# A change to a kernel

A Trainium2 kernel in raw Bass. Each change is traced through the code before it is run; then its result is given, and at the end why.

## The inputs

From the reference program:

~~~python
kernel_name = 'mk_adj_resnorm_d2_adj_r2_c2de1d'
~~~

The reference program's inputs, by name, type and shape:

~~~text
x: float32 [128, 64, 512]
adj: float32 [64, 64]
L0_gnn_W_lang: float32 [512, 512]
L0_gnn_W_grav: float32 [512, 512]
L0_gnn_W_V: float32 [512, 512]
L0_gnn_W_O: float32 [512, 512]
L0_gnn_gate_logit: float32 []
L0_gnn_log_sigma: float32 []
L1_gnn_bias: float32 [512]
~~~

## The kernel

This version passes the check below. Lines that stand in the diff are not repeated here, as marked.

~~~python
from contextlib import ExitStack
import concourse.bass as bass
from concourse import mybir
GRAPHS, NODES, DIM = 128, 64, 512
PART = 128
TOKENS = GRAPHS * NODES
BLOCK = 512
NB = TOKENS // BLOCK
TPB = BLOCK // PART
DC = DIM // PART
TRI = DC * (DC + 1) // 2
FILLS = 2 * DC + TPB
RING = 4
EPS = 1e-8
LN_EPS = 1e-5
(SUM_A, SUM_B, DIAG, SQ, SQ_MAX, GRAV_ROWS, DIAG_R, COS_ROWS, DIST, COS, A_LANG, A_GRAV, DEG,
 DEG_MAX, DEG_INV, FACTOR, SCALED, K_A, K_B) = range(1, 20)
ATTN_STEPS = 19
def tri(i, j):
    return (i * DC - i * (i - 1) // 2 + (j - i)) * PART
def build(nc, x, xT, adj, w_lang, w_grav, w_v, w_oT, gate, log_sigma, bias, consts, out):
    fp32, fp32r = mybir.dt.float32, mybir.dt.float32r
    ALU, ACT, AX = mybir.AluOpType, mybir.ActivationFunctionType, mybir.AxisListType
    x_blk = x.rearrange("(s t p) d -> s p t d", t=TPB, p=PART)
    out_blk = out.rearrange("(s t p) d -> s p t d", t=TPB, p=PART)
    with ExitStack() as ctx:
        def sb(name, shape, dt=fp32):
            return ctx.enter_context(nc.sbuf_tensor(name, shape, dt))
        def sem(name):
            return ctx.enter_context(nc.semaphore(name))
        h = sb("h", [PART, TPB, DIM])
        hT = sb("hT", [PART, DC, BLOCK])
        hT_hi = [sb(f"hT_hi{p}", [PART, DC, BLOCK], fp32r) for p in range(2)]
# ... lines 34 to 41 stand in the diff
        MT_lo = sb("MT_lo", [PART, DC, DIM], fp32r)
        PT = sb("PT", [PART, TPB, 2, PART])
        S = sb("S", [PART, 2, TPB, NODES])
        D = sb("D", [PART, 2, TPB, NODES])
        K = sb("K", [PART, TPB, PART])
        KT_hi = sb("KT_hi", [PART, TPB, PART], fp32r)
        KT_lo = sb("KT_lo", [PART, TPB, PART], fp32r)
        r = sb("r", [PART, TPB, DIM])
# ... lines 50 to 55 stand in the diff
        cst = sb("cst", [PART, 2 * PART + NODES])
        ident = cst[:, 0:PART]
        same = cst[:, PART:2 * PART]
        eye = cst[:, 2 * PART:2 * PART + NODES]
        adj2 = sb("adj2", [PART, NODES])
        mask = sb("mask", [PART, NODES])
        bias_b = sb("bias_b", [PART, DIM])
        scal = sb("scal", [PART, 2])
        gain = sb("gain", [PART, 2, TPB])
        wtmp = sb("wtmp", [PART, 4])
        neg_c = sb("neg_c", [PART, 1])
        sq = sb("sq", [PART, 2, TPB])
        rq = sb("rq", [PART, TPB])
        rn = sb("rn", [PART, TPB])
        deg = sb("deg", [PART, 2, TPB])
        minus_half = sb("minus_half", [PART, TPB])
        minus_one = sb("minus_one", [PART, TPB])
        ln_eps = sb("ln_eps", [PART, TPB])
        st = [sb(f"st{n}", [PART, TPB, 6]) for n in range(2)]
        mv = [sb(f"mv{n}", [PART, TPB, 2]) for n in range(2)]
        var_e = [sb(f"var_e{n}", [PART, TPB]) for n in range(2)]
        rstd = [sb(f"rstd{n}", [PART, TPB]) for n in range(2)]
        neg_m = [sb(f"neg_m{n}", [PART, TPB]) for n in range(2)]
        shift = [sb(f"shift{n}", [PART, TPB]) for n in range(2)]
        ring = [ctx.enter_context(nc.psum_tensor(f"ring{b}", [PART, BLOCK], fp32))
                for b in range(RING)]
        lowp = ctx.enter_context(nc.psum_tensor("lowp", [PART, TPB, 2, PART], fp32))
# ... lines 83 to 91 stand in the diff
        out_stored = sem("out_stored")
        w_hi_ready = sem("w_hi_ready")
        w_lo_ready = sem("w_lo_ready")
        act_setup = sem("act_setup")
        dve_setup = sem("dve_setup")
        pool_setup = sem("pool_setup")
        hT_hi_ready = sem("hT_hi_ready")
        hT_lo_ready = sem("hT_lo_ready")
        proj_filled = sem("proj_filled")
        proj_hi = sem("proj_hi")
        proj_lo = sem("proj_lo")
        gram_filled = sem("gram_filled")
        gram_taken = sem("gram_taken")
        pt_filled = sem("pt_filled")
        attn_step = sem("attn_step")
        rnorm_ready = sem("rnorm_ready")
        bcast_filled = sem("bcast_filled")
        exp_ready = sem("exp_ready")
        kt_filled = sem("kt_filled")
        kt_hi_ready = sem("kt_hi_ready")
        kt_lo_ready = sem("kt_lo_ready")
        ky_filled = sem("ky_filled")
        ky_taken = sem("ky_taken")
        stat = [sem(f"stat{n}") for n in range(2)]
        ln_step = [sem(f"ln_step{n}") for n in range(2)]
        h1_ready = sem("h1_ready")
        h1_lo_ready = sem("h1_lo_ready")
        mix_filled = sem("mix_filled")
# ... lines 120 to 125 stand in the diff
        def live(s, back):
            return not isinstance(s, int) or 0 <= s - back < NB
        def pipeline(eng, iteration):
            iteration(0, 0)
            iteration(1, 1)
            with eng.Fori(1, NB // 2 - 1) as i:
                iteration(2 * i, 0)
                iteration(2 * i + 1, 1)
            for s in range(NB - 2, NB + 2):
                iteration(s, s % 2)
# ... lines 136 to 145 stand in the diff
                sp.dma_start(adj2[g * NODES:(g + 1) * NODES, :], adj).then_inc(small_loaded, 16)
# ... lines 147 to 155 stand in the diff
                if live(s, -2):
                    sp.wait_ge(hT_lo_ready, s + 2)
                    sp.dma_start(hT[:, :, :], xT[s + 2]).then_inc(hT_loaded, 16)
                if live(s, 2):
                    sp.wait_ge(out_ready, TPB * (s - 1))
                    sp.dma_start(out_blk[s - 2], o[:, :, :]).then_inc(out_stored, 16)
                if live(s, 0):
                    if isinstance(s, int) and s == 0:
                        sp.wait_ge(w_lo_ready, 3 * DC)
                    else:
                        sp.wait_ge(ky_taken, TPB * s)
                    sp.dma_start(h[:, :, :], x_blk[s]).then_inc(h_loaded, 16)
            pipeline(sp, iteration)
# ... lines 169 to 184 stand in the diff
                    for k in range(DC):
                        sl = slice(i * PART, (i + 1) * PART)
                        terms.append((UT_hi[:, k, w, sl], UT_lo[:, k, w, sl],
                                      UT_hi[:, k, w, i * PART:], UT_lo[:, k, w, i * PART:]))
                    if i == 0:
                        pe.wait_ge(w_lo_ready, DC * (w + 1))
                    three_pass(ring[fill % RING][:, 0:DIM - i * PART], terms, proj_filled)
                    fill += 1
            pe.wait_ge(w_lo_ready, 4 * DC)
            for i in range(DC):
# ... lines 195 to 201 stand in the diff
                n = w * DC + j
                ge(pe, proj_lo, FILLS * (s + 1) + n - RING + 1)
                three_pass(ring[n % RING][:, :],
                           [(U_hi[w][:, tri(i, j):tri(i, j) + PART], U_lo[w][:, tri(i, j):tri(i, j) + PART],
                             hT_hi[p][:, i, :], hT_lo[p][:, i, :]) for i in range(j + 1)], proj_filled)
            def value_tile(s, p, t):
                n = 2 * DC + t
                ge(pe, proj_lo, FILLS * (s + 1) + n - RING + 1)
                sl = slice(t * PART, (t + 1) * PART)
# ... lines 211 to 285 stand in the diff
            split_weight(0)
            split_weight(1)
            split_weight(2)
            split_hT(0, 0)
            split_weight(3)
            act.wait_ge(small_loaded, 16 * SMALL_LOADS)
            act.activation(wtmp[:, 0:1], scal[:, 0:1], ACT.Exp, scale=-1.0).then_inc(act_setup, 1)
            act.activation(wtmp[:, 1:2], scal[:, 1:2], ACT.Exp, scale=-2.0).then_inc(act_setup, 1)
            fill = 0
            for w in range(2):
                for i in range(DC):
                    act.wait_ge(proj_filled, fill + 1)
                    act.activation(U_hi[w][:, tri(i, i):tri(i, i) + PART], ring[fill % RING][:, 0:PART],
                                   ACT.Copy, scale=0.5).then_inc(act_setup, 1)
                    if i < DC - 1:
                        act.activation(U_hi[w][:, tri(i, i) + PART:tri(i, i) + (DC - i) * PART],
                                       ring[fill % RING][:, PART:DIM - i * PART], ACT.Copy)\
                            .then_inc(act_setup, 1)
                    fill += 1
            for i in range(DC):
                act.wait_ge(proj_filled, fill + 1)
                act.activation(MT_hi[:, i, :], ring[fill % RING][:, :], ACT.Copy).then_inc(act_setup, 1)
                fill += 1
# ... lines 309 to 364 stand in the diff
            split_weight(2)
            dve.wait_ge(small_loaded, 16 * SMALL_LOADS)
            dve.wait_ge(pool_setup, 3)
            dve.tensor_tensor(mask[:, :], adj2[:, :], eye, ALU.mult).then_inc(dve_setup, 1)
            dve.wait_ge(dve_setup, 1)
            dve.tensor_tensor(mask[:, :], adj2[:, :], mask[:, :], ALU.subtract).then_inc(dve_setup, 1)
            dve.tensor_tensor(adj2[:, :], adj2[:, :], adj2[:, :], ALU.mult).then_inc(dve_setup, 1)
            dve.wait_ge(dve_setup, 3)
            for g in range(2):
                rows = slice(g * NODES, (g + 1) * NODES)
                dve.tensor_tensor(W1[rows, rows], adj2[rows, :], cst[rows, 2 * PART:2 * PART + NODES],
                                  ALU.add).then_inc(dve_setup, 1)
            dve.wait_ge(dve_setup, 5)
            dve.tensor_copy(W1_hi[:, :], W1[:, :]).then_inc(dve_setup, 1)
            dve.wait_ge(dve_setup, 6)
            dve.tensor_tensor(W1_lo[:, :], W1[:, :], W1_hi[:, :].bitcast(fp32), ALU.subtract)\
                .then_inc(dve_setup, 1)
            split_weight(3)
            dve.wait_ge(act_setup, 2)
            dve.tensor_scalar(neg_c[:, :], wtmp[:, 1:2], -0.5, None, ALU.mult).then_inc(dve_setup, 1)
            dve.tensor_scalar(wtmp[:, 2:3], wtmp[:, 0:1], 1.0, None, ALU.add).then_inc(dve_setup, 1)
            dve.wait_ge(dve_setup, 9)
            dve.reciprocal(wtmp[:, 3:4], wtmp[:, 2:3]).then_inc(dve_setup, 1)
            dve.wait_ge(dve_setup, 10)
            dve.tensor_copy(gain[:, 0, :], wtmp[:, 3:4].to_broadcast([PART, TPB])).then_inc(dve_setup, 1)
            dve.wait_ge(dve_setup, 11)
            dve.tensor_scalar(gain[:, 1, :], gain[:, 0, :], -1.0, 1.0, ALU.mult, ALU.add)\
                .then_inc(dve_setup, 1)
            fill, taken = 0, 2
            for w in range(2):
                for i in range(DC):
                    taken += 1 + (i < DC - 1)
                    dve.wait_ge(act_setup, taken)
                    diag = slice(tri(i, i), tri(i, i) + PART)
                    last = dve.scalar_tensor_tensor(U_lo[w][:, diag], ring[fill % RING][:, 0:PART], 0.5,
                                                    U_hi[w][:, diag].bitcast(fp32), ALU.mult, ALU.subtract)
                    if i < DC - 1:
                        rest = slice(tri(i, i) + PART, tri(i, i) + (DC - i) * PART)
                        last = dve.tensor_tensor(U_lo[w][:, rest], ring[fill % RING][:, PART:DIM - i * PART],
                                                 U_hi[w][:, rest].bitcast(fp32), ALU.subtract)
                    last.then_inc(proj_lo, 1)
                    fill += 1
            for i in range(DC):
                taken += 1
                dve.wait_ge(act_setup, taken)
                dve.tensor_tensor(MT_lo[:, i, :], ring[fill % RING][:, :], MT_hi[:, i, :].bitcast(fp32),
                                  ALU.subtract).then_inc(proj_lo, 1)
                fill += 1
            def take_lo(s, n, dst, hi):
                dve.wait_ge(proj_hi, FILLS * s + n + 1)
                dve.tensor_tensor(dst, ring[n % RING][:, :], hi.bitcast(fp32), ALU.subtract)\
                    .then_inc(proj_lo, 1)
            eye_b = eye.unsqueeze(1).to_broadcast([PART, 2 * TPB, NODES])
            eye_t = eye.unsqueeze(1).to_broadcast([PART, TPB, NODES])
            mask_t = mask[:, :].unsqueeze(1).to_broadcast([PART, TPB, NODES])
            def over_cols(v):
                return v.unsqueeze(2).to_broadcast([PART, v.shape[1], NODES])
            S_all = S[:, :, :, :].rearrange("p w t n -> p (w t) n")
            D_all = D[:, :, :, :].rearrange("p w t n -> p (w t) n")
            sq_all = sq[:, :, :].rearrange("p w t -> p (w t)")
            deg_all = deg[:, :, :].rearrange("p w t -> p (w t)")
# ... lines 426 to 536 stand in the diff
            pool.memset(W1[:, :], 0.0).then_inc(pool_setup, 1)
            pool.memset(K[:, :, :], 0.0).then_inc(pool_setup, 1)
            pool.memset(minus_half[:, :], -0.5).then_inc(pool_setup, 1)
            pool.memset(minus_one[:, :], -1.0).then_inc(pool_setup, 1)
            pool.memset(ln_eps[:, :], LN_EPS).then_inc(pool_setup, 1)
            pool.wait_ge(pool_setup, 5)
            def split_hT(k, p):
                pool.wait_ge(hT_hi_ready, k + 1)
                pool.tensor_tensor(hT_lo[p][:, :, :], hT[:, :, :], hT_hi[p][:, :, :].bitcast(fp32),
                                   ALU.subtract).then_inc(hT_lo_ready, 1)
            def norm_factors(n, k):
                pool.wait_ge(stat[n], 2 * TPB * (k + 1))
                pool.tensor_tensor(var_e[n][:, :], mv[n][:, :, 1], ln_eps[:, :], ALU.add)\
                    .then_inc(ln_step[n], 1)
                pool.tensor_tensor(neg_m[n][:, :], mv[n][:, :, 0], minus_one[:, :], ALU.mult)\
                    .then_inc(ln_step[n], 1)
                pool.wait_ge(ln_step[n], 4 * k + 2)
                pool.tensor_tensor(rstd[n][:, :], var_e[n][:, :], minus_half[:, :], ALU.pow)\
                    .then_inc(ln_step[n], 1)
                pool.wait_ge(ln_step[n], 4 * k + 3)
# ... lines 557 to 582 stand in the diff
           L0_gnn_log_sigma, L1_gnn_bias):
    import numpy as np
    import concourse.bacc as bacc
    from concourse.bass_utils import run_bass_kernel_spmd
    x = np.ascontiguousarray(x).reshape(TOKENS, DIM)
    same = np.zeros((PART, PART), np.float32)
    for g in range(PART // NODES):
        same[g * NODES:(g + 1) * NODES, g * NODES:(g + 1) * NODES] = 1.0
    arrays = {
        "x": x,
        "xT": np.ascontiguousarray(x.reshape(NB, BLOCK, DC, PART).transpose(0, 3, 2, 1)),
        "adj": np.ascontiguousarray(adj),
        "w_lang": np.ascontiguousarray(L0_gnn_W_lang),
        "w_grav": np.ascontiguousarray(L0_gnn_W_grav),
        "w_v": np.ascontiguousarray(L0_gnn_W_V),
        "w_oT": np.ascontiguousarray(np.asarray(L0_gnn_W_O).T),
        "gate": np.asarray(L0_gnn_gate_logit).reshape(1, 1),
        "log_sigma": np.asarray(L0_gnn_log_sigma).reshape(1, 1),
        "bias": np.ascontiguousarray(L1_gnn_bias).reshape(1, DIM),
        "consts": np.concatenate(
            [np.eye(PART, dtype=np.float32), same,
             np.concatenate([np.eye(NODES, dtype=np.float32)] * (PART // NODES))], axis=1),
    }
    nc = bacc.Bacc("TRN2", target_bir_lowering=False, num_devices=1)
    aps = {n: nc.dram_tensor(n, a.shape, mybir.dt.from_np(a.dtype), kind="ExternalInput").ap()
           for n, a in arrays.items()}
    aps["out"] = nc.dram_tensor("out", (TOKENS, DIM), mybir.dt.float32, kind="ExternalOutput").ap()
    build(nc, **aps)
    res = run_bass_kernel_spmd(nc, [arrays], core_ids=[0])
    return res.results[0]["out"].reshape(GRAPHS, NODES, DIM)
~~~

## The check

Each version is built for the chip and then run in the instruction-level simulator with its race detector on. The run must end, and the outputs must be finite and agree with the reference within bounds. A version can fail by a data race, a semaphore race, a deadlock, NaN or inf, wrong values, a read of memory that it has not written, or a refusal by the build. The simulator fills memory that was never written with NaN and refuses most reads of bytes that still belong to an earlier tile.

## Change 1, to the kernel above

~~~diff
--- before.py
+++ after.py
@@ -34,8 +34,8 @@
         hT_lo = [sb(f"hT_lo{p}", [PART, DC, BLOCK], fp32r) for p in range(2)]
         UT_hi = sb("UT_hi", [PART, DC, 2, BLOCK], fp32r)
         UT_lo = sb("UT_lo", [PART, DC, 2, BLOCK], fp32r)
-        y_hi = [sb(f"y_hi{p}", [PART, TPB, DIM], fp32r) for p in range(2)]
-        y_lo = [sb(f"y_lo{p}", [PART, TPB, DIM], fp32r) for p in range(2)]
+        y_hi = sb("y_hi", [PART, TPB, DIM], fp32r)
+        y_lo = sb("y_lo", [PART, TPB, DIM], fp32r)
         U_hi = [sb(f"U_hi{w}", [PART, TRI * PART], fp32r) for w in range(2)]
         U_lo = [sb(f"U_lo{w}", [PART, TRI * PART], fp32r) for w in range(2)]
         MT_hi = sb("MT_hi", [PART, DC, DIM], fp32r)
@@ -50,6 +50,7 @@
         h1_hi = sb("h1_hi", [PART, TPB, DIM], fp32r)
         h1_lo = sb("h1_lo", [PART, TPB, DIM], fp32r)
         o = sb("o", [PART, TPB, DIM])
+        w_stage = sb("w_stage", [PART, DC, DIM])
         W1 = sb("W1", [PART, PART])
         W1_hi = sb("W1_hi", [PART, PART], fp32r)
         W1_lo = sb("W1_lo", [PART, PART], fp32r)
@@ -83,9 +84,10 @@
         highp = ctx.enter_context(nc.psum_tensor("highp", [PART, TPB, 2, PART], fp32))
         low2 = lowp[:, :, :, :].rearrange("p (b t) w n -> p b (t w n)", b=2)
         high2 = highp[:, :, :, :].rearrange("p (b t) w n -> p b (t w n)", b=2)
-        bcast = high2[:, 0, :].rearrange("p (w t n) -> p w t n", w=2, t=TPB)
+        bcast = low2[:, 0, :].rearrange("p (w t n) -> p w t n", w=2, t=TPB)
+        mix_bank = [low2[:, 1, :], high2[:, 0, :], high2[:, 1, :], low2[:, 1, :]]
         KTp = high2[:, 1, :].rearrange("p (t n) -> p t n", t=TPB)
-        w_loaded = [sem(f"w_loaded{n}") for n in range(4)]
+        w_loaded = [sem(f"w_loaded{n}") for n in range(4 * DC)]
         small_loaded = sem("small_loaded")
         hT_loaded = sem("hT_loaded")
         h_loaded = sem("h_loaded")
@@ -120,6 +122,9 @@
         mix_taken = sem("mix_taken")
         out_ready = sem("out_ready")
         SMALL_LOADS = 6
+        w_raw = [r, o, h, w_stage]
+        w_hi = [UT_hi[:, :, 0, :], UT_hi[:, :, 1, :], y_hi[:, :, :], h1_hi[:, :, :]]
+        w_lo = [UT_lo[:, :, 0, :], UT_lo[:, :, 1, :], y_lo[:, :, :], h1_lo[:, :, :]]
         def ge(eng, semaphore, value):
             if not isinstance(value, int) or value > 0:
                 eng.wait_ge(semaphore, value)
@@ -136,10 +141,14 @@
         block = ctx.enter_context(nc.Block())
         @block.sync
         def _(sp):
-            stage = [r, o, h, r]
-            for n, w in enumerate([w_lang, w_grav, w_v]):
-                sp.dma_start(stage[n][:, :, :], w.rearrange("(c p) d -> p c d", p=PART))\
-                    .then_inc(w_loaded[n], 16)
+            def load_weight(n, w):
+                for c in range(DC):
+                    sp.dma_start(w_raw[n][:, c, :], w[c * PART:(c + 1) * PART, :])\
+                        .then_inc(w_loaded[n * DC + c], 16)
+            load_weight(0, w_lang)
+            load_weight(1, w_grav)
+            load_weight(2, w_v)
+            load_weight(3, w_oT)
             sp.dma_start(hT[:, :, :], xT[0]).then_inc(hT_loaded, 16)
             sp.dma_start(cst[:, :], consts).then_inc(small_loaded, 16)
             for g in range(2):
@@ -147,9 +156,6 @@
             sp.dma_start(bias_b[:, :], bias.to_broadcast([PART, DIM])).then_inc(small_loaded, 16)
             sp.dma_start(scal[:, 0:1], gate.to_broadcast([PART, 1])).then_inc(small_loaded, 16)
             sp.dma_start(scal[:, 1:2], log_sigma.to_broadcast([PART, 1])).then_inc(small_loaded, 16)
-            sp.wait_ge(w_lo_ready, DC)
-            sp.dma_start(r[:, :, :], w_oT.rearrange("(c p) d -> p c d", p=PART))\
-                .then_inc(w_loaded[3], 16)
             sp.wait_ge(hT_lo_ready, 1)
             sp.dma_start(hT[:, :, :], xT[1]).then_inc(hT_loaded, 16)
             def iteration(s, p):
@@ -169,16 +175,25 @@
             sp.wait_ge(out_stored, 16 * NB)
         @block.tensor
         def _(pe):
-            def three_pass(dst, terms, done):
+            def three_pass(dst, terms, done, start=True, stop=True):
                 last = None
                 for n, (a_hi, a_lo, b_hi, b_lo) in enumerate(terms):
-                    pe.matmul(dst, a_hi, b_hi, start=(n == 0), stop=False)
+                    pe.matmul(dst, a_hi, b_hi, start=(start and n == 0), stop=False)
                     pe.matmul(dst, a_hi, b_lo, start=False, stop=False)
-                    last = pe.matmul(dst, a_lo, b_hi, start=False, stop=(n == len(terms) - 1))
+                    last = pe.matmul(dst, a_lo, b_hi, start=False, stop=(stop and n == len(terms) - 1))
                 if done is not None:
                     last.then_inc(done, 1)
             fill = 0
-            for w in range(2):
+            for k in range(DC):
+                pe.wait_ge(w_lo_ready, k + 1)
+                for i in range(DC):
+                    sl = slice(i * PART, (i + 1) * PART)
+                    three_pass(ring[i][:, 0:DIM - i * PART],
+                               [(UT_hi[:, k, 0, sl], UT_lo[:, k, 0, sl],
+                                 UT_hi[:, k, 0, i * PART:], UT_lo[:, k, 0, i * PART:])],
+                               proj_filled if k == DC - 1 else None, start=(k == 0), stop=(k == DC - 1))
+            fill = DC
+            for w in range(1, 2):
                 for i in range(DC):
                     ge(pe, proj_lo, fill - RING + 1)
                     terms = []
@@ -195,7 +210,7 @@
                 ge(pe, proj_lo, fill - RING + 1)
                 sl = slice(i * PART, (i + 1) * PART)
                 three_pass(ring[fill % RING][:, :],
-                           [(y_hi[0][:, k, sl], y_lo[0][:, k, sl], y_hi[1][:, k, :], y_lo[1][:, k, :])
+                           [(y_hi[:, k, sl], y_lo[:, k, sl], h1_hi[:, k, :], h1_lo[:, k, :])
                             for k in range(DC)], proj_filled)
                 fill += 1
             def project(s, p, w, j):
@@ -211,75 +226,77 @@
                 three_pass(ring[n % RING][:, :],
                            [(hT_hi[p][:, c, sl], hT_lo[p][:, c, sl], MT_hi[:, c, :], MT_lo[:, c, :])
                             for c in range(DC)], proj_filled)
+            def gram_tile(s, p, t):
+                sl = slice(t * PART, (t + 1) * PART)
+                three_pass(lowp[:, t, :, :],
+                           [(hT_hi[p][:, j, sl], hT_lo[p][:, j, sl], UT_hi[:, j, :, sl], UT_lo[:, j, :, sl])
+                            for j in range(DC)], gram_filled if t == TPB - 1 else None)
+            def attend_tile(k, t):
+                if t == 0:
+                    pe.wait_ge(kt_lo_ready, k + 1)
+                if t >= 2:
+                    pe.wait_ge(ky_taken, TPB * k + t - 1)
+                three_pass(high2[:, t % 2, :],
+                           [(KT_hi[:, t, :], KT_lo[:, t, :], y_hi[:, t, :], y_lo[:, t, :])], ky_filled)
             def iteration(s, p):
-                q = 1 - p
-                cur, prev, prev2 = live(s, 0), live(s, 1), live(s, 2)
+                cur, prev = live(s, 0), live(s, 1)
                 if cur:
                     pe.wait_ge(hT_lo_ready, s + 1)
+                    for j in range(DC):
+                        project(s, p, 0, j)
                     for j in range(DC - 1):
-                        project(s, p, 0, j)
-                if prev:
-                    pe.wait_ge(gram_taken, s)
-                    ge(pe, ky_taken, TPB * (s - 1))
+                        project(s, p, 1, j)
+                if prev:
+                    pe.wait_ge(attn_step, ATTN_STEPS * (s - 1) + K_B)
+                    ge(pe, mix_taken, TPB * (s - 1))
+                    for t in range(TPB):
+                        last = pe.transpose(KTp[:, t, :], K[:, t, :], ident)
+                    last.then_inc(kt_filled, 1)
+                if cur:
+                    project(s, p, 1, DC - 1)
+                    pe.wait_ge(proj_lo, FILLS * (s + 1) + 2 * DC)
+                    gram_tile(s, p, 0)
+                    gram_tile(s, p, 1)
+                if prev:
+                    attend_tile(s - 1, 0)
+                if cur:
+                    gram_tile(s, p, 2)
+                if prev:
+                    attend_tile(s - 1, 1)
+                if cur:
+                    gram_tile(s, p, 3)
+                if prev:
+                    attend_tile(s - 1, 2)
+                    attend_tile(s - 1, 3)
+                if cur:
+                    value_tile(s, p, 0)
+                    pe.wait_ge(gram_taken, s + 1)
+                    ge(pe, ky_taken, TPB * s)
                     for t in range(TPB):
                         for w in range(2):
                             last = pe.transpose(highp[:, t, w, :], PT[:, t, w, :], ident)
                     last.then_inc(pt_filled, 1)
-                if cur:
-                    project(s, p, 0, DC - 1)
-                    for j in range(DC - 1):
-                        project(s, p, 1, j)
-                if prev:
-                    pe.wait_ge(attn_step, ATTN_STEPS * (s - 1) + DIAG_R)
-                    pe.matmul(bcast, same, D[:, :, :, :], start=True, stop=True).then_inc(bcast_filled, 1)
-                if cur:
-                    project(s, p, 1, DC - 1)
-                    value_tile(s, p, 0)
                     value_tile(s, p, 1)
-                if prev2:
-                    if prev:
-                        pe.wait_ge(gram_taken, s)
-                    for t in range(TPB):
-                        pe.wait_ge(h1_lo_ready, TPB * (s - 2) + t + 1)
-                        if t >= 2:
-                            pe.wait_ge(mix_taken, TPB * (s - 2) + t - 1)
-                        three_pass(low2[:, t % 2, :],
-                                   [(W1_hi[:, :], W1_lo[:, :], h1_hi[:, t, :], h1_lo[:, t, :])], mix_filled)
-                if prev:
-                    pe.wait_ge(attn_step, ATTN_STEPS * (s - 1) + K_B)
-                    for t in range(TPB):
-                        last = pe.transpose(KTp[:, t, :], K[:, t, :], ident)
-                    last.then_inc(kt_filled, 1)
-                if cur:
                     value_tile(s, p, 2)
                     value_tile(s, p, 3)
-                    pe.wait_ge(proj_lo, FILLS * (s + 1) + 2 * DC)
-                    ge(pe, mix_taken, TPB * (s - 1))
+                    pe.wait_ge(attn_step, ATTN_STEPS * s + DIAG_R)
+                    pe.matmul(bcast, same, D[:, :, :, :], start=True, stop=True).then_inc(bcast_filled, 1)
+                if prev:
                     for t in range(TPB):
-                        sl = slice(t * PART, (t + 1) * PART)
-                        three_pass(lowp[:, t, :, :],
-                                   [(hT_hi[p][:, j, sl], hT_lo[p][:, j, sl],
-                                     UT_hi[:, j, :, sl], UT_lo[:, j, :, sl]) for j in range(DC)],
-                                   gram_filled if t == TPB - 1 else None)
-                if prev:
-                    pe.wait_ge(kt_lo_ready, s)
-                    for t in range(TPB):
-                        if t >= 2:
-                            pe.wait_ge(ky_taken, TPB * (s - 1) + t - 1)
-                        three_pass(high2[:, t % 2, :],
-                                   [(KT_hi[:, t, :], KT_lo[:, t, :], y_hi[q][:, t, :], y_lo[q][:, t, :])],
-                                   ky_filled)
+                        pe.wait_ge(h1_lo_ready, TPB * (s - 1) + t + 1)
+                        if t == TPB - 1:
+                            pe.wait_ge(mix_taken, TPB * (s - 1) + 1)
+                        three_pass(mix_bank[t],
+                                   [(W1_hi[:, :], W1_lo[:, :], h1_hi[:, t, :], h1_lo[:, t, :])], mix_filled)
             pe.wait_ge(small_loaded, 16 * SMALL_LOADS)
             pe.wait_ge(dve_setup, 9)
             pipeline(pe, iteration)
         @block.scalar
         def _(act):
-            stage = [r, o, h, r]
-            w_hi = [UT_hi[:, :, 0, :], UT_hi[:, :, 1, :], y_hi[0][:, :, :], y_hi[1][:, :, :]]
             def split_weight(n):
-                act.wait_ge(w_loaded[n], 16)
                 for c in range(DC):
-                    act.activation(w_hi[n][:, c, :], stage[n][:, c, :], ACT.Copy).then_inc(w_hi_ready, 1)
+                    act.wait_ge(w_loaded[n * DC + c], 16)
+                    act.activation(w_hi[n][:, c, :], w_raw[n][:, c, :], ACT.Copy).then_inc(w_hi_ready, 1)
             def split_hT(k, p):
                 act.wait_ge(hT_loaded, 16 * (k + 1))
                 act.activation(hT_hi[p][:, :, :], hT[:, :, :], ACT.Copy).then_inc(hT_hi_ready, 1)
@@ -309,56 +326,64 @@
             def take_hi(s, n, dst):
                 act.wait_ge(proj_filled, FILLS * (s + 1) + n + 1)
                 act.activation(dst, ring[n % RING][:, :], ACT.Copy).then_inc(proj_hi, 1)
-            def norm_tile(k, n, t, dst, src, done):
+            def norm_tile(n, t, dst, src, done):
                 act.activation(dst, src, ACT.Identity, bias=shift[n][:, t:t + 1],
                                scale=rstd[n][:, t:t + 1]).then_inc(done, 1)
             def iteration(s, p):
                 cur, prev, prev2 = live(s, 0), live(s, 1), live(s, 2)
                 def h1_tile(t):
-                    if prev2:
+                    if prev:
                         if t == 0:
-                            act.wait_ge(ln_step[0], 4 * (s - 1))
-                        norm_tile(s - 2, 0, t, h1_hi[:, t, :], r[:, t, :], h1_ready)
-                        norm_tile(s - 2, 0, t, r[:, t, :], r[:, t, :], h1_ready)
-                if prev:
-                    act.wait_ge(gram_filled, s)
-                    act.activation(PT[:, :, :, :], lowp[:, :, :, :], ACT.Copy).then_inc(gram_taken, 1)
-                for n in range(2 * DC):
+                            act.wait_ge(ln_step[0], 4 * s)
+                        norm_tile(0, t, h1_hi[:, t, :], r[:, t, :], h1_ready)
+                        norm_tile(0, t, r[:, t, :], r[:, t, :], h1_ready)
+                def take_u(n):
                     if cur:
                         take_hi(s, n, UT_hi[:, n % DC, n // DC, :])
-                    if 1 <= n <= TPB:
-                        h1_tile(n - 1)
+                def take_y(t):
+                    if cur:
+                        take_hi(s, 2 * DC + t, y_hi[:, t, :])
+                take_u(0)
                 if prev:
                     act.wait_ge(attn_step, ATTN_STEPS * (s - 1) + DIST)
                     act.activation(S[:, 1, :, :], S[:, 1, :, :], ACT.Exp, scale=neg_c[:, 0:1])\
                         .then_inc(exp_ready, 1)
-                if cur:
-                    take_hi(s, 2 * DC, y_hi[p][:, 0, :])
-                    take_hi(s, 2 * DC + 1, y_hi[p][:, 1, :])
+                for n in range(1, DC):
+                    take_u(n)
                 if live(s, -1):
-                    ge(act, gram_filled, s)
                     split_hT(s + 1, 1 - p)
+                for n in range(DC, 2 * DC - 1):
+                    take_u(n)
+                if prev2:
+                    act.wait_ge(ln_step[1], 4 * (s - 1))
+                    norm_tile(1, 0, o[:, 0, :], o[:, 0, :], out_ready)
+                    norm_tile(1, 1, o[:, 1, :], o[:, 1, :], out_ready)
                 if prev:
                     act.wait_ge(kt_filled, s)
                     act.activation(KT_hi[:, :, :], KTp, ACT.Copy).then_inc(kt_hi_ready, 1)
-                if cur:
-                    take_hi(s, 2 * DC + 2, y_hi[p][:, 2, :])
-                    take_hi(s, 2 * DC + 3, y_hi[p][:, 3, :])
+                take_u(2 * DC - 1)
                 if prev2:
-                    act.wait_ge(ln_step[1], 4 * (s - 1))
-                    for t in range(TPB):
-                        norm_tile(s - 2, 1, t, o[:, t, :], o[:, t, :], out_ready)
+                    norm_tile(1, 2, o[:, 2, :], o[:, 2, :], out_ready)
+                    norm_tile(1, 3, o[:, 3, :], o[:, 3, :], out_ready)
+                if cur:
+                    act.wait_ge(gram_filled, s + 1)
+                    act.activation(PT[:, :, :, :], lowp[:, :, :, :], ACT.Copy).then_inc(gram_taken, 1)
+                take_y(0)
+                h1_tile(0)
+                take_y(1)
+                h1_tile(1)
+                h1_tile(2)
+                take_y(2)
+                h1_tile(3)
+                take_y(3)
             act.wait_ge(dve_setup, 9)
             pipeline(act, iteration)
         @block.vector
         def _(dve):
-            stage = [r, o, h, r]
-            w_hi = [UT_hi[:, :, 0, :], UT_hi[:, :, 1, :], y_hi[0][:, :, :], y_hi[1][:, :, :]]
-            w_lo = [UT_lo[:, :, 0, :], UT_lo[:, :, 1, :], y_lo[0][:, :, :], y_lo[1][:, :, :]]
             def split_weight(n):
                 for c in range(DC):
                     dve.wait_ge(w_hi_ready, n * DC + c + 1)
-                    dve.tensor_tensor(w_lo[n][:, c, :], stage[n][:, c, :], w_hi[n][:, c, :].bitcast(fp32),
+                    dve.tensor_tensor(w_lo[n][:, c, :], w_raw[n][:, c, :], w_hi[n][:, c, :].bitcast(fp32),
                                       ALU.subtract).then_inc(w_lo_ready, 1)
             split_weight(0)
             split_weight(1)
@@ -426,111 +451,124 @@
             gain_all = gain[:, :, :].rearrange("p w t -> p (w t)")
             def iteration(s, p):
                 cur, prev, prev2 = live(s, 0), live(s, 1), live(s, 2)
-                def attn(step):
-                    dve.wait_ge(attn_step, ATTN_STEPS * (s - 1) + step)
+                def attn(k, step):
+                    dve.wait_ge(attn_step, ATTN_STEPS * k + step)
                 def take_u(n):
                     if cur:
                         take_lo(s, n, UT_lo[:, n % DC, n // DC, :], UT_hi[:, n % DC, n // DC, :])
                 def take_y(t):
                     if cur:
-                        take_lo(s, 2 * DC + t, y_lo[p][:, t, :], y_hi[p][:, t, :])
-                def statistics(n, k, t, src):
+                        take_lo(s, 2 * DC + t, y_lo[:, t, :], y_hi[:, t, :])
+                def statistics(n, t, src):
                     dve.bn_stats(st[n][:, t, :], src).then_inc(stat[n], 1)
                 def aggregate(n):
                     for t in range(TPB):
                         dve.bn_aggr(mv[n][:, t, :], st[n][:, t, :]).then_inc(stat[n], 1)
+                def add_bias(t):
+                    if prev2:
+                        if t == 0:
+                            ge(dve, out_stored, 16 * (s - 2))
+                        dve.wait_ge(mix_filled, TPB * (s - 2) + t + 1)
+                        dve.tensor_tensor(o[:, t, :], mix_bank[t], bias_b[:, :], ALU.add)\
+                            .then_inc(mix_taken, 1)
+                def out_statistics(t):
+                    if prev2:
+                        dve.wait_ge(mix_taken, TPB * (s - 2) + t + 1)
+                        statistics(1, t, o[:, t, :])
+                take_u(0)
+                if prev:
+                    dve.wait_ge(bcast_filled, s)
+                    attn(s - 1, COS_ROWS)
+                    dve.tensor_tensor(S[:, 1, :, :], bcast[:, 1, :, :], S[:, 1, :, :], ALU.add)\
+                        .then_inc(attn_step, 1)
+                    dve.tensor_tensor(S[:, 0, :, :], bcast[:, 0, :, :], S[:, 0, :, :], ALU.mult)\
+                        .then_inc(attn_step, 1)
+                add_bias(0)
+                add_bias(1)
+                add_bias(2)
+                take_u(1)
+                if prev:
+                    attn(s - 1, COS)
+                    dve.scalar_tensor_tensor(S[:, 0, :, :], S[:, 0, :, :], 0.0, mask_t, ALU.max, ALU.mult)\
+                        .then_inc(attn_step, 1)
+                add_bias(3)
+                take_u(2)
+                if prev:
+                    dve.wait_ge(exp_ready, s)
+                    dve.scalar_tensor_tensor(S[:, 1, :, :], S[:, 1, :, :], 1.0, mask_t, ALU.min, ALU.mult)\
+                        .then_inc(attn_step, 1)
+                    attn(s - 1, A_GRAV)
+                    dve.reduce_sum(deg_all, S_all, AX.X).then_inc(attn_step, 1)
+                    attn(s - 1, DEG)
+                    dve.tensor_scalar(deg_all, deg_all, EPS, None, ALU.max).then_inc(attn_step, 1)
+                    attn(s - 1, DEG_MAX)
+                    dve.reciprocal(deg_all, deg_all).then_inc(attn_step, 1)
+                    attn(s - 1, DEG_INV)
+                    dve.tensor_tensor(deg_all, deg_all, gain_all, ALU.mult).then_inc(attn_step, 1)
+                    attn(s - 1, FACTOR)
+                    dve.tensor_tensor(S_all, S_all, over_cols(deg_all), ALU.mult).then_inc(attn_step, 1)
+                    attn(s - 1, SCALED)
+                    for g in range(2):
+                        rows = slice(g * NODES, (g + 1) * NODES)
+                        dve.tensor_tensor(K[rows, :, rows], S[rows, 0, :, :], S[rows, 1, :, :], ALU.add)\
+                            .then_inc(attn_step, 1)
+                take_u(3)
+                out_statistics(0)
+                out_statistics(1)
+                take_u(4)
+                out_statistics(2)
+                out_statistics(3)
                 if prev2:
-                    dve.wait_ge(stat[0], 2 * TPB * (s - 2) + TPB)
-                take_u(0)
+                    dve.wait_ge(stat[1], 2 * TPB * (s - 2) + TPB)
+                take_u(5)
                 if prev2:
+                    aggregate(1)
+                take_u(6)
+                if prev:
+                    dve.wait_ge(kt_hi_ready, s)
+                    dve.tensor_tensor(KT_lo[:, :, :], KTp, KT_hi[:, :, :].bitcast(fp32), ALU.subtract)\
+                        .then_inc(kt_lo_ready, 1)
+                take_u(7)
+                if prev:
+                    dve.wait_ge(h_loaded, 16 * s)
+                    for t in range(TPB):
+                        dve.wait_ge(ky_filled, TPB * (s - 1) + t + 1)
+                        dve.tensor_tensor(r[:, t, :], high2[:, t % 2, :], h[:, t, :], ALU.add)\
+                            .then_inc(ky_taken, 1)
+                        if t >= 1:
+                            dve.wait_ge(ky_taken, TPB * (s - 1) + t)
+                            statistics(0, t - 1, r[:, t - 1, :])
+                    dve.wait_ge(ky_taken, TPB * s)
+                    statistics(0, TPB - 1, r[:, TPB - 1, :])
+                    dve.wait_ge(stat[0], 2 * TPB * (s - 1) + TPB)
+                take_y(0)
+                if prev:
                     aggregate(0)
-                take_u(1)
-                take_u(2)
-                if prev:
-                    dve.wait_ge(pt_filled, s)
+                if cur:
+                    dve.wait_ge(pt_filled, s + 1)
                     for g in range(2):
                         rows = slice(g * NODES, (g + 1) * NODES)
                         dve.tensor_tensor(S[rows, :, :, :].rearrange("p w t n -> p t w n"),
                                           highp[rows, :, :, rows], PT[rows, :, :, rows], ALU.add)\
                             .then_inc(attn_step, 1)
-                    attn(SUM_B)
+                    attn(s, SUM_B)
                     dve.tensor_tensor(D_all, S_all, eye_b, ALU.mult).then_inc(attn_step, 1)
-                    attn(DIAG)
+                    attn(s, DIAG)
                     dve.reduce_sum(sq_all, D_all, AX.X).then_inc(attn_step, 1)
-                    attn(SQ)
+                    attn(s, SQ)
                     dve.tensor_scalar(rq[:, :], sq[:, 0, :], EPS * EPS, None, ALU.max)\
                         .then_inc(attn_step, 1)
                     dve.scalar_tensor_tensor(S[:, 1, :, :], S[:, 1, :, :], -2.0, over_cols(sq[:, 1, :]),
                                              ALU.mult, ALU.add).then_inc(attn_step, 1)
-                take_u(3)
-                take_u(4)
-                if prev:
-                    dve.wait_ge(rnorm_ready, s)
+                take_y(1)
+                take_y(2)
+                if cur:
+                    dve.wait_ge(rnorm_ready, s + 1)
                     dve.tensor_tensor(D[:, 0, :, :], eye_t, over_cols(rn[:, :]), ALU.mult)\
                         .then_inc(attn_step, 1)
                     dve.tensor_tensor(S[:, 0, :, :], S[:, 0, :, :], over_cols(rn[:, :]), ALU.mult)\
                         .then_inc(attn_step, 1)
-                take_u(5)
-                take_u(6)
-                if prev:
-                    dve.wait_ge(bcast_filled, s)
-                    attn(COS_ROWS)
-                    dve.tensor_tensor(S[:, 1, :, :], bcast[:, 1, :, :], S[:, 1, :, :], ALU.add)\
-                        .then_inc(attn_step, 1)
-                    dve.tensor_tensor(S[:, 0, :, :], bcast[:, 0, :, :], S[:, 0, :, :], ALU.mult)\
-                        .then_inc(attn_step, 1)
-                    attn(COS)
-                    dve.scalar_tensor_tensor(S[:, 0, :, :], S[:, 0, :, :], 0.0, mask_t, ALU.max, ALU.mult)\
-                        .then_inc(attn_step, 1)
-                take_u(7)
-                if prev:
-                    dve.wait_ge(exp_ready, s)
-                    dve.scalar_tensor_tensor(S[:, 1, :, :], S[:, 1, :, :], 1.0, mask_t, ALU.min, ALU.mult)\
-                        .then_inc(attn_step, 1)
-                    attn(A_GRAV)
-                    dve.reduce_sum(deg_all, S_all, AX.X).then_inc(attn_step, 1)
-                    attn(DEG)
-                    dve.tensor_scalar(deg_all, deg_all, EPS, None, ALU.max).then_inc(attn_step, 1)
-                    attn(DEG_MAX)
-                    dve.reciprocal(deg_all, deg_all).then_inc(attn_step, 1)
-                    attn(DEG_INV)
-                    dve.tensor_tensor(deg_all, deg_all, gain_all, ALU.mult).then_inc(attn_step, 1)
-                    attn(FACTOR)
-                    dve.tensor_tensor(S_all, S_all, over_cols(deg_all), ALU.mult).then_inc(attn_step, 1)
-                    attn(SCALED)
-                    for g in range(2):
-                        rows = slice(g * NODES, (g + 1) * NODES)
-                        dve.tensor_tensor(K[rows, :, rows], S[rows, 0, :, :], S[rows, 1, :, :], ALU.add)\
-                            .then_inc(attn_step, 1)
-                take_y(0)
-                take_y(1)
-                if prev2:
-                    ge(dve, out_stored, 16 * (s - 2))
-                    for t in range(TPB):
-                        dve.wait_ge(mix_filled, TPB * (s - 2) + t + 1)
-                        dve.tensor_tensor(o[:, t, :], low2[:, t % 2, :], bias_b[:, :], ALU.add)\
-                            .then_inc(mix_taken, 1)
-                    for t in range(TPB):
-                        dve.wait_ge(mix_taken, TPB * (s - 2) + t + 1)
-                        statistics(1, s - 2, t, o[:, t, :])
-                    dve.wait_ge(stat[1], 2 * TPB * (s - 2) + TPB)
-                if prev:
-                    dve.wait_ge(kt_hi_ready, s)
-                    dve.tensor_tensor(KT_lo[:, :, :], KTp, KT_hi[:, :, :].bitcast(fp32), ALU.subtract)\
-                        .then_inc(kt_lo_ready, 1)
-                if prev2:
-                    aggregate(1)
-                take_y(2)
                 take_y(3)
-                if prev:
-                    dve.wait_ge(h_loaded, 16 * s)
-                    for t in range(TPB):
-                        dve.wait_ge(ky_filled, TPB * (s - 1) + t + 1)
-                        dve.tensor_tensor(r[:, t, :], high2[:, t % 2, :], h[:, t, :], ALU.add)\
-                            .then_inc(ky_taken, 1)
-                    for t in range(TPB):
-                        dve.wait_ge(ky_taken, TPB * (s - 1) + t + 1)
-                        statistics(0, s - 1, t, r[:, t, :])
             pipeline(dve, iteration)
         @block.gpsimd
         def _(pool):
@@ -557,26 +595,26 @@
                 pool.tensor_tensor(shift[n][:, :], neg_m[n][:, :], rstd[n][:, :], ALU.mult)\
                     .then_inc(ln_step[n], 1)
             def iteration(s, p):
-                prev, prev2 = live(s, 1), live(s, 2)
+                cur, prev, prev2 = live(s, 0), live(s, 1), live(s, 2)
                 def h1_rest(t):
-                    if prev2:
-                        pool.wait_ge(h1_ready, 2 * (TPB * (s - 2) + t + 1))
+                    if prev:
+                        pool.wait_ge(h1_ready, 2 * (TPB * (s - 1) + t + 1))
                         pool.tensor_tensor(h1_lo[:, t, :], r[:, t, :], h1_hi[:, t, :].bitcast(fp32),
                                            ALU.subtract).then_inc(h1_lo_ready, 1)
-                if prev2:
-                    norm_factors(0, s - 2)
-                h1_rest(0)
-                h1_rest(1)
-                if prev:
-                    pool.wait_ge(attn_step, ATTN_STEPS * (s - 1) + SQ_MAX)
-                    pool.tensor_tensor(rn[:, :], rq[:, :], minus_half[:, :], ALU.pow)\
-                        .then_inc(rnorm_ready, 1)
-                h1_rest(2)
-                h1_rest(3)
                 if prev2:
                     norm_factors(1, s - 2)
                 if live(s, -1):
                     split_hT(s + 1, 1 - p)
+                if prev:
+                    norm_factors(0, s - 1)
+                h1_rest(0)
+                if cur:
+                    pool.wait_ge(attn_step, ATTN_STEPS * s + SQ_MAX)
+                    pool.tensor_tensor(rn[:, :], rq[:, :], minus_half[:, :], ALU.pow)\
+                        .then_inc(rnorm_ready, 1)
+                h1_rest(1)
+                h1_rest(2)
+                h1_rest(3)
             split_hT(0, 0)
             pipeline(pool, iteration)
 def kernel(x, adj, L0_gnn_W_lang, L0_gnn_W_grav, L0_gnn_W_V, L0_gnn_W_O, L0_gnn_gate_logit,
~~~

### Trace

**Step 1. The diff in order.**
- `y_hi`, `y_lo` become single buffers, and `w_stage` is new.
- `bcast` moves from high bank 0 to low bank 0. `mix_bank` is low 1, high 0, high 1, low 1.
- Weight loads are cut per chunk with 16 semaphores `w_loaded`. `w_raw`, `w_hi`, `w_lo` become shared lists, and W_O goes to `w_stage`, `h1_hi`, `h1_lo`.
- PE setup: the first product runs k-outermost over four ring banks, and the M product reads `y_*` and `h1_*`.
- PE iteration: gram, PT transposes and `bcast` now belong to block s; K transposes, attend and mix belong to block s-1.
- ACT, DVE and Pool are reordered to match. DVE's bias add of block s-2 follows `take_u(0)`.

**Step 2. Space.** Two 8 KiB tensors go (one `y_hi`, one `y_lo`) and one 8 KiB `w_stage` comes, so SBUF use shrinks. PSUM allocations do not change.

**Step 3. Weight staging.** Each chunk of 128 rows has its own semaphore. ACT waits `w_loaded[n * DC + c]` at 16 before reading that chunk, and DVE waits `w_hi_ready` at `n * DC + c + 1`. `h` is reloaded by `x_blk[0]` only after `w_lo_ready` reaches 12, that is, after DVE's last read of weight 2; ACT's read came earlier through `w_hi_ready`. Who overwrites `h1_hi` first? ACT in iteration 1, long after `proj_filled` reported the M product. That order holds.

**Step 4. k-outermost setup product.** Four accumulation groups are open together, in `ring[0]` to `ring[3]`. They occupy four different banks, so a `start` in one clears no bits of another, by the zero region rule of the Trainium skill's PSUM page. `start=(k == 0)` opens each, and only k=3 increments `proj_filled`, giving 4. With w=1, fill runs 4 to 7, then M runs 8 to 11, for 12 fills in all. `w_lo_ready` k+1 covers chunk k of weight 0. The counts agree with `FILLS` = 8+4 = 12.

**Step 5. Single y buffer.** Could ACT overwrite `y_hi[:, 0, :]` while attend of block s-1 reads it? `take_y(0)` waits for `value_tile(s, p, 0)`, issued on PE after all four attend tiles. The TensorE page says MATMULs complete in program order, so that increment covers the reads. `y_lo` follows through `proj_hi`.

**Step 6. Low bank 0.** `gram_tile(s, p, 0)` overwrites the `bcast` of s-1. PE has waited `attn_step` at `ATTN_STEPS * (s - 1) + K_B`, beyond DVE's reads. `bcast` of s overwrites gram data after `gram_taken` s+1. Both are ordered.

**Step 7. High banks.** KTp (high 1) waits `mix_taken` 4(s-1), so mix tiles of s-2 are drained. Attend tile 1 on high 1 comes after `kt_lo_ready`, and DVE's KT_lo read itself follows ACT's KT_hi. PT transposes wait `ky_taken` 4s. Mix tiles 1 and 2 follow the DIAG_R wait, which is past DVE's read of `highp`.

**Step 8. Iteration 0 by hand.** PE projects n=0 to 7; DVE takes all eight; `proj_lo` reaches 20. Grams 0 to 3 run, then value 0. ACT copies PT (`gram_taken` 1), PE transposes, and `pt_filled` is 1. DVE, after `take_y(0)`, waits `pt_filled` 1 and reaches SQ_MAX; Pool, after `split_hT(1, 1)`, raises `rnorm_ready`. Value tiles 1 to 3 need `proj_lo` 18, 19 and 20. DIAG_R arrives, and PE issues `bcast`. No mix occurs. At the end `proj_filled` is 24 and `proj_hi` is 12.

**Step 9. Iteration 1 up to the mix.** PE projects n=0 to 6; n=6 needs `proj_lo` 27, met by DVE's `take_u(2)`. DVE then builds K and increments K_B; ACT's Exp comes after its `take_u(0)`, so there is no cycle. PE transposes K, ACT copies KT_hi before its `take_u(7)`, and DVE produces KT_lo after `take_u(6)`. Attend tiles and `ky_taken` reach 4, and `stat[0]` reaches 8 with `aggregate(0)`. Pool computes the factors, ACT writes h1 tiles, and Pool writes `h1_lo`. PE passes DIAG_R of block 1 and issues `bcast`. `proj_filled` is now 36, `proj_hi` 24.

**Step 10. Mix at s=1.** Tiles 0, 1 and 2 need only `h1_lo_ready` 1, 2, 3, and are issued. Tile 3 reuses low bank 1, guarded by:
`if t == TPB - 1: pe.wait_ge(mix_taken, TPB * (s - 1) + 1)`, which is `mix_taken >= 1`.
Who increments `mix_taken`? Only `add_bias`, under `if prev2`. For block 0 that is DVE iteration 2; in iteration 1 `prev2` is false. What stands before it in iteration 2? The first statement is `take_u(0)`, and `cur` is true.
- `take_lo(2, 0, ...)` waits `proj_hi >= 12*2 + 0 + 1 = 25`; the value is 24.
- The 25th increment is ACT's `take_hi(2, 0, ...)`, waiting `proj_filled >= 12*3 + 0 + 1 = 37`; the value is 36.
- The 37th fill is `project(2, 0, 0, 0)` on PE, the start of iteration 2, which stands behind mix tile 3 of iteration 1.

So PE waits on DVE, DVE on ACT, and ACT on PE.

**Step 11. Can anything break the cycle?** `proj_filled` comes only from `three_pass` calls on PE, and each queue's waits hold back what follows. The three earlier mix tiles raise `mix_filled` to 3, but DVE has not reached `dve.wait_ge(mix_filled, ...)`. The ring is free, yet PE cannot issue the projection. The former order waited for `mix_taken` in the same iteration number as DVE's adds; the new one straddles iterations. Nothing lets DVE pass `take_u(0)`.

**Step 12. Remaining places.** `add_bias(0)` waits `out_stored` 16(s-2), which SP supplies after `out_ready`. `o` is first written by `add_bias` after its weight use. `out_statistics` waits each tile's `mix_taken`. No unordered pair shows up before the stall.

**Step 13. Weighing.** The cycle is certain on every schedule, at the first mix of the run, with NB = 16 making block 2 live. No race or unwritten read was found earlier in setup, iteration 0 or iteration 1. The forecast is that the run stops with PE at `mix_taken >= 1`, DVE at `proj_hi >= 25` and ACT at `proj_filled >= 37`.

Verdict before the run: it deadlocks (chance of passing: 3 in 100).

### Result

The version deadlocked.

~~~text
DeadlockException: Deadlock detected!
simulate(): machine quiescent with 15 timeline(s) still parked — deadlock:
  Core 0: DVE waits for ACT, ACT waits for PE, PE waits for DVE.
  The program has branches, so an instruction said to be still to come may never run.
  Core 0: DVE is stuck at I-2386 (TensorTensor, kernel.py:440): proj_hi (Sem128) is 24 and must be >= 25. ACT I-1891 (Activation, kernel.py:328) would add 1, but ACT is stuck at it; 47 more instructions would add to it.
  Core 0: ACT is stuck at I-1891 (Activation, kernel.py:328): proj_filled (Sem127) is 36 and must be >= 37. PE I-738 (Matmult, kernel.py:183) would add 1, but comes 9 instructions after I-718, where
~~~

## Trying a fix

Step 10 found this cycle: DVE parked in `take_u(0)` at `proj_hi` 24 of 25, ACT at `proj_filled` 36 of 37, PE's next fill behind mix tile 3. Its `mix_taken` increment must precede `take_u(0)`; moving `add_bias(0)` there keeps the bank guard.

~~~diff
--- before.py
+++ after.py
@@ -476,4 +476,5 @@
                         dve.wait_ge(mix_taken, TPB * (s - 2) + t + 1)
                         statistics(1, t, o[:, t, :])
+                add_bias(0)
                 take_u(0)
                 if prev:
@@ -484,5 +485,4 @@
                     dve.tensor_tensor(S[:, 0, :, :], bcast[:, 0, :, :], S[:, 0, :, :], ALU.mult)\
                         .then_inc(attn_step, 1)
-                add_bias(0)
                 add_bias(1)
                 add_bias(2)
~~~

`add_bias(0)` needs only mix tile 0 and, through `out_stored`, the store of block s-3; both come from the preceding iteration. Its increment releases mix tile 3, then the projection for `take_u(0)`. Counts, order of adds and space stay the same. K transposes and grams still wait for all four adds. The earlier `o` write stays behind its store. The remaining risk is a later fault that the first stall hid. Chance of passing: 90 in 100.

The patched version passed the check.

The pass confirms that the run now ends with valid outputs; the patched version was not run on a chip. The patch cures the cycle and keeps every bank and guard of the change. "must precede `take_u(0)`" holds only while tile 3 keeps its bank, guard and place on PE.

## Why change 1 failed

The deciding rule comes from the code: a wait holds back what follows on its queue, so the increment that PE waits for must not need work behind that wait. Before the change, PE mixed block s-2 in the iteration in which DVE added its bias, after value tiles 0 and 1, so `take_y(1)` could finish first. A chip would hang too, since these semaphore waits can never be satisfied.

The trace in hindsight. Steps 10 and 11 decided it, and both hold.

Step 7 is false at s=16: "Mix tiles 1 and 2 follow the DIAG_R wait". That wait stands under `if cur:`, which is false there. Those tiles are ordered by `h1_lo_ready` instead, which follows the layer-norm statistics and thus all four `ky_taken` increments.

The first run settles only that execution gets as far as the stall. Step 12's view of the later `out_stored` and `out_statistics` order was first run in the patched version, which passed. The trace named no second fault, and none showed.

To carry over. When a software pipeline moves a producer one iteration earlier than its consumer, check each buffer-reuse wait inside the producer: the increment it needs must not stand, on the consumer's queue, behind a wait that needs, directly or through another engine, work that the producer issues after its reuse wait.
